# A change to a kernel

A Trainium2 kernel in Tile for eight cores. Each change is traced through the code before it is run; then its result is given, and at the end why.

## The inputs

From the reference program:

~~~python
kernel_name = 'mk_conv_seq_d2_conv_nchw512_r2_a267be'
~~~

The reference program's inputs, by name, type and shape, before any split over the cores:

~~~text
x: bfloat16 [8, 256, 32, 32]
L0_conv_gamma: bfloat16 [256]
L0_conv_beta: bfloat16 [256]
L0_conv_w_qkv: bfloat16 [768, 256]
L0_conv_b_qkv: bfloat16 [768]
L0_conv_w_proj: bfloat16 [256, 256]
L0_conv_b_proj: bfloat16 [256]
L1_conv_gn_w: bfloat16 [256]
L1_conv_gn_b: bfloat16 [256]
L1_conv_qkv_w: bfloat16 [768, 256]
L1_conv_proj_w: bfloat16 [256, 256]
L1_conv_proj_b: bfloat16 [256]
~~~

## The kernel

This version passes the check below.

~~~python
import numpy as np
from concourse import bass, mybir
F32 = mybir.dt.float32
BF16 = mybir.dt.bfloat16
F16 = mybir.dt.float16
I32 = mybir.dt.int32
ACT = mybir.ActivationFunctionType
ALU = mybir.AluOpType
AX = mybir.AxisListType
ET = mybir.EngineType
S = 1024
H = 512
SCALE = float(1.0 / np.sqrt(32.0))
EPS = 1e-5
MROW = 64.0
SAFE = 0.0
RUNS = [(0, 256, 0), (256, 256, 0), (0, 512, 1), (0, 512, 2), (0, 512, 3),
        (512, 512, 0), (512, 512, 1), (512, 512, 2), (512, 256, 3), (768, 256, 3)]
PROJ0 = {4: (0, 512), 8: (512, 256), 9: (768, 256)}
def input_shard_spec():
    return {"x": (("core_a", "core_b", "hbm"), None, None, None)}
class Obj:
    pass
def kernel(tc, ins, outs):
    nc = tc.nc
    out = outs[0]
    ctxs = []
    def enter(cm, keep=True):
        p = cm.__enter__()
        if keep:
            ctxs.append(cm)
        return p
    const = enter(tc.sbuf_pool(name="const", bufs=1))
    work = enter(tc.sbuf_pool(name="work", bufs=1))
    small = enter(tc.sbuf_pool(name="small", bufs=3))
    ppool = enter(tc.sbuf_pool(name="pp", bufs=10))
    abspool = enter(tc.sbuf_pool(name="abp", bufs=3))
    ms = tc.manual_schedule(engines={ET.PE, ET.Activation, ET.DVE})
    ms.__enter__()
    ident_d = nc.inline_tensor(np.eye(128, dtype=np.float32), name="ident_c")
    gmat = np.kron(np.eye(16, dtype=np.float32), np.full((8, 8), 1.0 / 8, np.float32))
    gmat_d = nc.inline_tensor(gmat, name="gmat_c")
    x_s = const.tile([128, 2, S], BF16, name="x_s")
    xv = ins["x"][0].rearrange("(k p) h w -> p k (h w)", p=128)
    def loads(name, wq, wp, gam, bet, bq, bp, eng):
        L = Obj()
        L.name = name
        L.wn = const.tile([128, 6, 256], BF16, name="wn" + name)
        L.wpn = const.tile([128, 2, 256], BF16, name="wpn" + name)
        eng.dma_start(out=L.wn[:], in_=wq.rearrange("(t p) k -> p t k", p=128))
        L.gbb = const.tile([128, 3, 2], BF16, name="gbb" + name)
        L.brow = None
        if bq is not None:
            L.brow = const.tile([1, 768], BF16, name="brow" + name)
            eng.dma_start(out=L.brow[:], in_=bq.rearrange("(a n) -> a n", a=1))
        eng.dma_start(out=L.wpn[:], in_=wp.rearrange("(g p) k -> p g k", p=128))
        for i, v in enumerate((gam, bet, bp)):
            eng.dma_start(out=L.gbb[:, i, :], in_=v.rearrange("(k p) -> p k", p=128))
        return L
    for k in range(2):
        for hf in range(2):
            (nc.sync if k == 0 else nc.scalar).dma_start(out=x_s[:, k, hf * H:(hf + 1) * H], in_=xv[:, k, hf * H:(hf + 1) * H])
    ident_f = const.tile([128, 128], F32, name="ident_f")
    nc.sync.dma_start(out=ident_f[:], in_=ident_d[:, :])
    gmat_s = const.tile([128, 128], F32, name="gmat_s")
    L0 = loads("a", ins["L0_conv_w_qkv"], ins["L0_conv_w_proj"], ins["L0_conv_gamma"], ins["L0_conv_beta"],
               ins["L0_conv_b_qkv"], ins["L0_conv_b_proj"], nc.sync)
    nc.scalar.dma_start(out=gmat_s[:], in_=gmat_d[:, :])
    L1 = loads("b", ins["L1_conv_qkv_w"], ins["L1_conv_proj_w"], ins["L1_conv_gn_w"], ins["L1_conv_gn_b"],
               None, ins["L1_conv_proj_b"], nc.sync)
    nc.scalar.preload_act_table_set("natural_log_exp_and_others")
    ident = const.tile([128, 128], BF16, name="ident")
    identm = const.tile([128, 128], BF16, name="identm")
    ones = const.tile([128, 32], BF16, name="ones")
    one1 = const.tile([1, 1], BF16, name="one1")
    eps_t = const.tile([128, 1], F32, name="eps_t")
    nms = [const.tile([128, 4, 128], BF16, name=f"nms{i}") for i in range(2)]
    for L in (L0, L1):
        n = L.name
        L.wqkT = const.tile([128, 2, 2, 8, 64], BF16, name="wqkT" + n)
        L.wvT = const.tile([128, 2, 256], BF16, name="wvT" + n)
        L.wpT = const.tile([128, 2, 256], BF16, name="wpT" + n)
        L.gb = const.tile([128, 3, 2], F32, name="gb" + n)
        L.bar = const.tile([1, 2, 8, 64], BF16, name="bar" + n)
        L.bvr = const.tile([1, 256], BF16, name="bvr" + n)
        L.bqk = const.tile([128, 8], F32, name="bqk" + n)
        L.be = const.tile([128, 2], F32, name="be" + n)
    nc.gpsimd.memset(L0.wqkT[:], 0.0)
    nc.gpsimd.memset(L0.bar[:], 0.0)
    nc.gpsimd.memset(L0.bar[:, 1, :, 32:33], MROW)
    nc.gpsimd.memset(one1[:], 1.0)
    nc.gpsimd.memset(eps_t[:], EPS)
    nc.gpsimd.memset(ones[:], 1.0)
    nc.gpsimd.memset(nms[0][:], 0.0)
    nc.gpsimd.memset(nms[1][:], 0.0)
    nc.gpsimd.memset(L1.wqkT[:], 0.0)
    nc.gpsimd.memset(L1.bar[:], 0.0)
    nc.gpsimd.memset(L1.bar[:, 1, :, 32:33], MROW)
    x1 = const.tile([128, 2, S], F32, name="x1")
    x2 = const.tile([128, 2, S], BF16, name="x2")
    st = const.tile([128, 2, 2, 6], F32, name="st")
    st1 = [const.tile([128, 2, 2], F32, name=f"st1_{i}") for i in range(3)]
    gmat2 = const.tile([128, 128], F32, name="gmat2")
    def prep_w(L, psum_tile, cp):
        for k in range(2):
            ps = psum_tile([128, 768], BF16)
            for t in range(6):
                nc.tensor.transpose(ps[:, 128 * t:128 * (t + 1)], L.wn[:, t, 128 * k:128 * (k + 1)], ident[:])
            v = ps[:].rearrange("p (h t c) -> p t h c", h=8, t=3)
            cp(L.wqkT[:, k, 0, :, 0:32], v[:, 0])
            cp(L.wqkT[:, k, 1, :, 0:32], v[:, 1])
            cp(L.wvT[:, k].rearrange("p (h c) -> p h c", c=32), v[:, 2])
    def prep_p(L, psum_tile, cp):
        ps = psum_tile([128, 2, 2, 128], BF16)
        for k in range(2):
            for g in range(2):
                nc.tensor.transpose(ps[:, k, g], L.wpn[:, g, 128 * k:128 * (k + 1)], ident[:])
        cp(L.wpT[:].rearrange("p k o -> p (k o)"), ps[:].rearrange("p k g o -> p (k g o)"))
    def prep_b1(L):
        nc.gpsimd.tensor_copy(L.gb[:], L.gbb[:])
        if L.brow is not None:
            v = L.brow[:].rearrange("p (h t c) -> p t h c", h=8, t=3)
            for t in range(2):
                nc.gpsimd.tensor_copy(L.bar[:, t, :, 0:32], v[:, t])
            nc.gpsimd.tensor_copy(L.bvr[:].rearrange("p (h c) -> p h c", c=32), v[:, 2])
    def prep_b2(L, psum_tile):
        ps = psum_tile([128, 16], F32)
        for t in range(2):
            for p in range(4):
                nc.tensor.matmul(ps[:, 4 * t + p:4 * t + p + 1], lhsT=L.bar[:, t, 2 * p:2 * p + 2, :].rearrange("p a b -> p (a b)"), rhs=one1[:], start=True, stop=True)
        if L.brow is not None:
            for g in range(2):
                nc.tensor.matmul(ps[:, 8 + g:9 + g], lhsT=L.bvr[:, 128 * g:128 * (g + 1)], rhs=one1[:], start=True, stop=True)
        nc.vector.tensor_copy(L.bqk[:], ps[:, 0:8])
        if L.brow is not None:
            L.bv = const.tile([128, 2], BF16, name="bv" + L.name)
            nc.vector.tensor_copy(L.bv[:], ps[:, 8:10])
    def prep_be(L, psum_tile):
        if L.brow is None:
            nc.vector.tensor_copy(L.be[:], L.gb[:, 2, :])
            return
        ps = psum_tile([128, 2], F32)
        for o in range(2):
            for g in range(2):
                nc.tensor.matmul(ps[:, o:o + 1], lhsT=L.wpT[:, g, 128 * o:128 * (o + 1)], rhs=L.bv[:, g:g + 1], start=(g == 0), stop=(g == 1))
        nc.vector.tensor_add(L.be[:], ps[:], L.gb[:, 2, :])
    def stats(xin, k, hf):
        nc.vector.bn_stats(st[:, k, hf], xin[:, k, hf * H:(hf + 1) * H])
    def stats_done(x0):
        mv = small.tile([128, 2, 2], F32, name="mv")
        for k in range(2):
            nc.vector.bn_aggr(mv[:, k], st[:, k])
        for k in range(2):
            nc.vector.scalar_tensor_tensor(mv[:, k, 1:2], mv[:, k, 0:1], mv[:, k, 0:1], mv[:, k, 1:2], ALU.mult, ALU.add)
        return [(gmat_s, mv)]
    def group_norm(L, xin, xn, parts, psum_tile):
        pg = psum_tile([128, 2, 2], F32)
        for n_, (g, mv) in enumerate(parts):
            nc.tensor.matmul(pg[:].rearrange("p a b -> p (a b)"), lhsT=g[:], rhs=mv[:].rearrange("p a b -> p (a b)"), start=(n_ == 0), stop=(n_ == len(parts) - 1))
        mg = small.tile([128, 2, 2], F32, name="mg")
        nc.vector.tensor_copy(mg[:], pg[:])
        var = small.tile([128, 2], F32, name="var")
        nc.vector.tensor_mul(var[:], mg[:, :, 0], mg[:, :, 0])
        nc.vector.tensor_sub(var[:], mg[:, :, 1], var[:])
        nc.scalar.activation(var[:], var[:], ACT.Ln, bias=eps_t[:])
        nc.scalar.activation(var[:], var[:], ACT.Exp, scale=-0.5)
        ab = small.tile([128, 2, 2], F32, name="ab")
        t_ = small.tile([128, 2], F32, name="t_")
        nc.vector.tensor_mul(ab[:, :, 0], var[:], L.gb[:, 0, :])
        nc.vector.tensor_mul(t_[:], mg[:, :, 0], ab[:, :, 0])
        nc.vector.tensor_sub(ab[:, :, 1], L.gb[:, 1, :], t_[:])
        for hf in range(2):
            c = slice(hf * H, (hf + 1) * H)
            nc.vector.tensor_scalar(xn[:, 0, c], xin[:, 0, c], ab[:, 0, 0:1], ab[:, 0, 1:2], ALU.mult, ALU.add)
            nc.scalar.activation(xn[:, 1, c], xin[:, 1, c], ACT.Identity, scale=ab[:, 1, 0:1], bias=ab[:, 1, 1:2])
    qa = [work.tile([128, S], F16, name=f"qa{p}") for p in range(4)]
    ka = [work.tile([128, S], F16, name=f"ka{p}") for p in range(4)]
    ks = [work.tile([128, H], F16, name=f"ks{p}") for p in range(4)]
    kd = [work.tile([128, H], F16, name=f"kd{p}") for p in range(4)]
    vt = work.tile([128, 8, 256], BF16, name="vt")
    a_t = work.tile([128, 2, S], BF16, name="a_t")
    xn = work.tile([128, 2, S], F16, name="xn")
    def qk(L, p, t, hf, psum_tile, eng):
        dst = (qa if t == 0 else ka)[p]
        ps = psum_tile([128, H], F32)
        for k in range(2):
            nc.tensor.matmul(ps[:], lhsT=L.wqkT[:, k, t, 2 * p:2 * p + 2, :].rearrange("p a b -> p (a b)"), rhs=xn[:, k, hf * H:(hf + 1) * H], start=(k == 0), stop=(k == 1))
        bias = L.bqk[:, 4 * t + p:4 * t + p + 1]
        d = dst[:, hf * H:(hf + 1) * H]
        if eng is nc.scalar:
            nc.scalar.activation(d, ps[:], ACT.Identity, bias=bias)
        else:
            nc.vector.tensor_scalar(d, ps[:], bias, None, ALU.add)
    def ksd(p):
        t1, t2 = ka[p][:, 0:H], ka[p][:, H:S]
        nc.gpsimd.tensor_sub(kd[p][:], t1, t2)
        nc.gpsimd.tensor_add(ks[p][:], t1, t2)
    def vproj(L, tt, psum_tile, eng):
        ps = psum_tile([128, 2, 256], F32)
        for u in range(2):
            for k in range(2):
                nc.tensor.matmul(ps[:, u], lhsT=xn[:, k, (2 * tt + u) * 128:(2 * tt + u + 1) * 128], rhs=L.wvT[:, k, :], start=(k == 0), stop=(k == 1))
        if eng is nc.scalar:
            nc.scalar.copy(vt[:, 2 * tt:2 * tt + 2], ps[:])
        else:
            nc.vector.tensor_copy(vt[:, 2 * tt:2 * tt + 2], ps[:])
    def max_half(r, si, th, mx, mxtile):
        c0, n, p = RUNS[r]
        s0 = c0 + si * 128
        ps = mxtile([128, 2, H], F32)
        for j in range(2):
            nc.tensor.matmul(ps[:, j], lhsT=qa[p][64 * j:64 * j + 64, s0:s0 + 128], rhs=ka[p][64 * j:64 * j + 64, th * H:(th + 1) * H], start=True, stop=True)
        nc.vector.tensor_reduce(mx[:, si, :, th], ps[:], AX.X, ALU.max)
    def max_abs(r, si, mxtile):
        c0, n, p = RUNS[r]
        s0 = c0 + si * 128
        ps = mxtile([128, 2, H], F32)
        for j in range(2):
            nc.tensor.matmul(ps[:, j], lhsT=qa[p][64 * j:64 * j + 64, s0:s0 + 128], rhs=kd[p][64 * j:64 * j + 64, :], start=True, stop=True)
        ab = abspool.tile([128, 2, H], F32, name="ab_s")
        nc.scalar.activation(ab[:].rearrange("p a b -> p (a b)"), ps[:].rearrange("p a b -> p (a b)"), ACT.Abs)
        return ab
    def max_both(r, si, ab, mx, mxtile):
        c0, n, p = RUNS[r]
        s0 = c0 + si * 128
        ps = mxtile([128, 2, H], F32)
        for j in range(2):
            nc.tensor.matmul(ps[:, j], lhsT=qa[p][64 * j:64 * j + 64, s0:s0 + 128], rhs=ks[p][64 * j:64 * j + 64, :], start=True, stop=True)
        for j in range(2):
            jk = abspool.tile([128, H], BF16, name="jk")
            nc.vector.tensor_tensor_reduce(out=jk[:], in0=ps[:, j], in1=ab[:, j], scale=0.5, scalar=-3.0e38, op0=ALU.add, op1=ALU.max, accum_out=mx[:, si, j, 0:1])
    def max_fold(r, mx):
        k = RUNS[r][1] // 128
        nc.vector.tensor_max(nms[r % 2][:, 0:k, 32::64], mx[:, 0:k, :, 0], mx[:, 0:k, :, 1])
    def max_turn(r, mxtile):
        c0, n, p = RUNS[r]
        ps = mxtile([128, H], F32)
        for si in range(n // 128):
            nc.tensor.matmul(ps[:, si * 128:(si + 1) * 128], lhsT=nms[r % 2][:, si], rhs=identm[:], start=True, stop=True)
        dst = qa[p][:, c0:c0 + n]
        nc.vector.tensor_add(dst, dst, ps[:, 0:n])
    def score_mm(ps, r, i, j):
        c0, n, p = RUNS[r]
        nc.tensor.matmul(ps, lhsT=ka[p][64 * j:64 * j + 64, i * 128:(i + 1) * 128], rhs=qa[p][64 * j:64 * j + 64, c0:c0 + n], start=True, stop=True)
    def av(r, i, pt, acc):
        c0, n, p = RUNS[r]
        vo = 64 * (p % 2)
        so = 64 - vo
        for j in range(2):
            h = 2 * p + j
            nc.tensor.matmul(acc[vo + 32 * j:vo + 32 * j + 32, 0:n], lhsT=vt[:, i, 32 * h:32 * h + 32], rhs=pt[:, j, 0:n], start=(i == 0), stop=(i == 7))
        for j in range(2):
            nc.tensor.matmul(acc[so + 32 * j:so + 32 * j + 32, 0:n], lhsT=ones[:], rhs=pt[:, j, 0:n], start=(i == 0), stop=(i == 7))
    def norm(r, acc):
        c0, n, p = RUNS[r]
        vo = 64 * (p % 2)
        so = 64 - vo
        rc = small.tile([128, H], F32, name="r")
        t = rc[vo:vo + 64, 0:n]
        nc.scalar.activation(t, acc[so:so + 64, 0:n], ACT.Ln)
        nc.scalar.activation(t, t, ACT.Exp, scale=-1.0)
        def mul():
            nc.vector.tensor_mul(a_t[vo:vo + 64, p // 2, c0:c0 + n], acc[vo:vo + 64, 0:n], t)
        return mul
    def proj0(c0, n, psum_tile, acc_out):
        c = slice(c0, c0 + n)
        for o in range(2):
            ps = psum_tile([128, H], F32)
            for g in range(2):
                nc.tensor.matmul(ps[:, 0:n], lhsT=L0.wpT[:, g, 128 * o:128 * (o + 1)], rhs=a_t[:, g, c], start=(g == 0), stop=(g == 1))
            nc.vector.scalar_tensor_tensor(x1[:, o, c], ps[:, 0:n], L0.be[:, o:o + 1], x_s[:, o, c], ALU.add, ALU.add, accum_out=acc_out[:, o, 0:1])
    def square(c0, n, o, acc_out):
        sq_ = abspool.tile([128, H], BF16, name="sqj")
        nc.scalar.activation(sq_[:, 0:n], x1[:, o, c0:c0 + n], ACT.Square, accum_out=acc_out[:, o, 1:2])
    acp = nc.scalar.copy
    AVLAG = 3
    p0 = tc.psum_pool(name="psum0", bufs=3)
    pp0 = p0.__enter__()
    def sc0(shape, dt):
        return pp0.tile(shape, dt, name="sc", tag="sc")
    def mx0(shape, dt):
        return pp0.tile(shape, dt, name="mx", tag="mx", bufs=2)
    warm = const.tile([128, H], BF16, name="warm")
    nc.vector.memset(warm[:], 0.0)
    def heat(n):
        ps = pp0.tile([128, H], F32, name="acc", tag="acc", bufs=1)
        for _ in range(n):
            nc.tensor.matmul(ps[:], lhsT=warm[:, 0:128], rhs=warm[:], start=True, stop=True)
    nc.vector.tensor_copy(ident[:], ident_f[:])
    heat(10)
    for k in range(2):
        for hf in range(2):
            stats(x_s, k, hf)
    prep_w(L0, sc0, acp)
    heat(8)
    prep_b1(L0)
    group_norm(L0, x_s, xn, stats_done(x_s), mx0)
    prep_b2(L0, mx0)
    heat(5)
    qk(L0, 0, 1, 0, mx0, nc.vector)
    qk(L0, 0, 1, 1, mx0, nc.scalar)
    qk(L0, 0, 0, 0, sc0, nc.scalar)
    nc.gpsimd.tensor_scalar(identm[:], ident_f[:], -1.0 / MROW, None, ALU.mult)
    nc.gpsimd.tensor_scalar(gmat2[:], gmat_s[:], 1.0 / S, None, ALU.mult)
    NP = 10
    HEAT = 4600
    zeros = warm
    T = Obj()
    T.pe = T.act = T.dve = 0.0
    T.mode = 0
    T.hist = []
    T.sc = [0.0] * 3
    T.mx = [0.0] * 2
    T.nsc = T.nmx = 0
    MM, LAT, SW = 0.24, 0.2, 0.2
    qready = {}
    ptfree = [0.0] * 80
    ptready = {}
    pts, accs = {}, {}
    accfree = 0.0
    muls = []
    done = set()
    def pe(start, dur, mode, weight=0):
        if mode != T.mode:
            start = max(start, T.pe + SW)
            T.mode = mode
        T.pe = max(T.pe, start) + dur
        T.hist.append((T.pe, weight))
        return T.pe + LAT
    def on_act(ready, dur):
        T.act = max(T.act, ready) + dur
        return T.act + LAT
    def on_dve(ready, dur):
        T.dve = max(T.dve, ready) + dur
        return T.dve + LAT
    fl = []
    def add(name, dl, tp, ta, f):
        fl.append((name, dl, tp, ta, f))
    base = [0]
    for c0, n, p in RUNS:
        base.append(base[-1] + n // 64)
    for p in (1, 2, 3):
        d0 = base[p + 1] - 5
        for n_, (t, hf) in enumerate(((1, 0), (1, 1), (0, 0))):
            add(f"k{p}" if n_ == 2 else "", d0 + n_, 0.45, 0.57, lambda p=p, t=t, hf=hf: qk(L0, p, t, hf, sc0, nc.scalar))
        add(f"s{p}", d0 + 3, 0.0, 0.0, lambda p=p: ksd(p))
        if p == 1:
            for tt in range(4):
                add("v" if tt == 3 else "", base[2] + tt, 0.9, 0.48, lambda tt=tt: vproj(L0, tt, sc0, nc.scalar))
    for p in range(4):
        add(f"q{p}b", base[4] + p, 0.45, 0.57, lambda p=p: qk(L0, p, 0, 1, sc0, nc.scalar))
    add("", 30, 0.3, 0.5, lambda: prep_p(L0, sc0, acp))
    add("p", 31, 0.3, 0.0, lambda: prep_be(L0, sc0))
    add("", 40, 0.0, 0.0, lambda: prep_b1(L1))
    add("", 41, 1.0, 2.0, lambda: prep_w(L1, sc0, acp))
    add("", 46, 0.3, 0.5, lambda: prep_p(L1, sc0, acp))
    add("", 48, 0.3, 0.0, lambda: prep_b2(L1, sc0))
    add("", 50, 0.3, 0.0, lambda: prep_be(L1, sc0))
    ksd(0)
    NR = len(RUNS)
    msteps = []
    for r in range(NR):
        for si in range(RUNS[r][1] // 128):
            for h in range(2):
                msteps.append((r, si, h))
                if r and si == 0 and h == 1:
                    msteps.append((r - 1, "turn", 0))
    msteps.append((NR - 1, "turn", 0))
    NV = 8 * NR
    ms_ = {}
    mi = 0
    nm_issued = 0
    def flush_muls(force=False):
        nonlocal accfree
        while muls and (force or muls[0][0] <= T.dve + 0.1):
            rdy, r, f = muls.pop(0)
            f()
            accfree = on_dve(rdy, 0.07 + RUNS[r][1] / 960)
            accs.pop(r)
            if r in PROJ0:
                projs.append(r)
    projs = []
    sqs = []
    def flush_sqs(force=False):
        while sqs and (force or sqs[0][0] <= T.act):
            t, c0, n, o, st_ = sqs.pop(0)
            square(c0, n, o, st_)
            on_act(t, 0.2 + n / 1200)
    abst, absready, ksready = {}, {}, {0: 3.0}
    def want_assist(r, si):
        c0, n, p = RUNS[r]
        if si >= n // 128 or T.dve < ksready.get(p, 1e9):
            return False
        avail = 16 * len(qready) - ei
        left = 2 * (n // 128 - si) + 1
        return T.act + 0.53 * avail + 1.0 < T.dve + 1.131 * left
    def issue_m():
        nonlocal mi, nm_issued
        r, si, h = msteps[mi]
        mi += 1
        n = RUNS[r][1]
        bank = T.nmx % 2
        T.nmx += 1
        flush_muls()
        if si == "turn":
            if r == NR - 1:
                max_fold(r, ms_[r])
                on_dve(0, 0.3)
            t = pe(max(T.mx[bank], T.dve if r == NR - 1 else 0.0), 0.3, 0)
            max_turn(r, mx0)
            qready[r] = T.mx[bank] = on_dve(t, 0.07 + n / 960)
            del ms_[r]
            return
        nm_issued += 1
        if si == 0 and h == 0:
            ms_[r] = small.tile([128, 4, 2, 2], F32, name="mxs")
            nc.gpsimd.memset(ms_[r][:], -3.0e38)
            if r:
                max_fold(r - 1, ms_[r - 1])
                on_dve(0, 0.1)
        if h == 1 and want_assist(r, si + 1):
            t = pe(T.mx[bank], MM, 0, 512)
            abst[r, si + 1] = max_abs(r, si + 1, mx0)
            T.mx[bank] = absready[r, si + 1] = on_act(t, 0.904)
            bank = T.nmx % 2
            T.nmx += 1
        if (r, si) in abst:
            if h == 0:
                T.nmx -= 1
                return
            t = pe(T.mx[bank], MM, 0, 512)
            max_both(r, si, abst.pop((r, si)), ms_[r], mx0)
            T.mx[bank] = on_dve(max(t, absready[r, si]), 1.22)
        else:
            t = pe(T.mx[bank], MM, 0, 512)
            max_half(r, si, h, ms_[r], mx0)
            T.mx[bank] = on_dve(t, 1.131)
        flush_muls()
    ei = 0
    ai = 0
    def wide(j):
        return j == 0 and mi == len(msteps)
    def issue_e():
        nonlocal ei
        flush_sqs()
        v, j = divmod(ei, 2)
        ei += 1
        r, i = divmod(v, 8)
        n = RUNS[r][1]
        if wide(j):
            ei += 1
            bank = T.nmx % 2
            T.nmx += 1
            pts[v] = ppool.tile([128, 2, H], BF16, name="pt_s")
            ps = mx0([128, 2, H], F32)
            for j in range(2):
                score_mm(ps[:, j, 0:n], r, i, j)
            t = pe(max(T.mx[bank], qready[r], ptfree[v]), MM * n / 512, 0, n)
            if n == H:
                nc.scalar.activation(pts[v][:].rearrange("p a b -> p (a b)"), ps[:].rearrange("p a b -> p (a b)"), ACT.Exp, scale=SCALE)
            else:
                nc.scalar.activation(pts[v][:, :, 0:n], ps[:, :, 0:n], ACT.Exp, scale=SCALE)
            T.mx[bank] = ptready[v, 0] = ptready[v, 1] = on_act(t, 0.05 + n / 600)
            return
        bank = T.nsc % 3
        T.nsc += 1
        if j == 0:
            pts[v] = ppool.tile([128, 2, H], BF16, name="pt_s")
        ps = sc0([128, H], F32)
        score_mm(ps[:, 0:n], r, i, j)
        t = pe(max(T.sc[bank], qready[r], ptfree[v]), (MM if j == 0 else MM / 2) * n / 512, 0, n / 2)
        nc.scalar.activation(pts[v][:, j, 0:n], ps[:, 0:n], ACT.Exp, scale=SCALE)
        T.sc[bank] = ptready[v, j] = on_act(t, 0.05 + n / 1200)
    def issue_a(n):
        nonlocal ai
        for k in range(n):
            v = ai
            ai += 1
            r, i = divmod(v, 8)
            w = RUNS[r][1]
            if i == 0:
                accs[r] = pp0.tile([128, H], F32, name="acc", tag="acc", bufs=1)
            t = pe(max(ptready[v, 1], accfree if i == 0 else 0.0), MM * w / 512, 1, w)
            av(r, i, pts.pop(v), accs[r])
            if v + NP < NV:
                ptfree[v + NP] = t
            if i < 7 and k == n - 1:
                heat = min(3, max(0, int(HEAT - sum(y for x, y in T.hist if x > T.pe - 3.4)) // 512)) if T.pe + 0.5 < T.due < INF else 0
                for _ in range(heat):
                    t = pe(0.0, MM, 1, 512)
                    for c in range(4):
                        nc.tensor.matmul(accs[r][32 * c:32 * c + 32, 0:w], lhsT=zeros[:, 0:32], rhs=zeros[:, 0:w], start=False, stop=False)
            if i == 7:
                t = on_act(on_act(t, 0.05 + w / 1200), 0.093 + w / 1200)
                muls.append((t, r, norm(r, accs[r])))
    def issue_f(it):
        name, dl, tp, ta, f = it
        fl.remove(it)
        n = {"p": 1, "": 1}.get(name, 1)
        bank = T.nsc % 3
        if tp:
            T.nsc += 1
        t = pe(T.sc[bank] if tp else 0.0, tp, 0)
        f()
        if ta:
            T.sc[bank] = on_act(t, ta)
        elif tp:
            T.sc[bank] = on_dve(t, 0.08)
        done.add(name)
        if name[:1] == "s":
            ksready[int(name[1])] = max(T.act, T.dve) + 3.0
    def issue_p():
        r = projs.pop(0)
        c0, n = PROJ0[r]
        t = pe(max(T.sc), 2 * MM * n / 256, 0)
        T.nsc += 2
        st_ = st1[list(PROJ0).index(r)]
        proj0(c0, n, sc0, st_)
        t = on_dve(t, 0.13 + n / 480)
        sqs.extend((t, c0, n, o, st_) for o in range(2))
    INF = 1e9
    def av_ready():
        r = ai // 8
        if "v" not in done or ai >= ei // 2:
            return 0
        if ai % 8 == 0 and r and (muls or r in accs or (r - 1) in accs):
            return 0
        return min(3, ei // 2 - ai, 8 * r + 8 - ai)
    while mi < len(msteps) or ei < 2 * NV or ai < NV or fl or projs or muls or sqs:
        se = sm = INF
        due = INF
        pick = None
        if mi < len(msteps):
            r = msteps[mi][0]
            c0, n, p = RUNS[r]
            if (p == 0 or f"k{p}" in done) and (c0 < H or f"q{p}b" in done):
                sm = max(T.pe, T.mx[T.nmx % 2])
                due = max(sm, T.dve - LAT - MM)
                pick = issue_m
        elif muls:
            flush_muls(True)
            continue
        if ei < 2 * NV and ei // 16 in qready and ei // 2 - ai < NP:
            v = ei // 2
            se = max(T.pe, T.mx[T.nmx % 2] if wide(ei % 2) else T.sc[T.nsc % 3], qready[ei // 16], ptfree[v])
            d = max(se, T.act - LAT - MM)
            if d <= due:
                due = d
                pick = issue_e
        T.due = due
        na = av_ready()
        if fl and nm_issued >= fl[0][1]:
            issue_f(fl[0])
            continue
        if na and ei // 2 - ai >= NP - 2:
            issue_a(na)
            continue
        if not na and muls and ei // 2 - ai >= NP - 2:
            flush_muls(True)
            continue
        if na:
            w = RUNS[ai // 8][1]
            last = ptready[ai + na - 1, 1]
            while na > 1 and max(T.pe + SW, last) + na * MM * w / 512 + SW > due + 0.15:
                na -= 1
                last = ptready[ai + na - 1, 1]
            t = max(T.pe + SW, last, accfree if ai % 8 == 0 else 0.0) + na * MM * w / 512 + SW
            if t <= due + 0.15 and (na > 1 or w < H or mi == len(msteps) or t < due - 0.5 or (ai + na) % 8 == 0):
                issue_a(na)
                continue
        if projs and "p" in done and max(T.pe, max(T.sc)) + 1.2 <= due + 0.4:
            issue_p()
            continue
        if fl:
            it = fl[0]
            t = max(T.pe, T.sc[T.nsc % 3] if it[2] else 0.0) + it[2]
            if t <= due + 0.15 and T.act < T.pe + 1.2:
                issue_f(it)
                continue
        if pick is not None:
            gap = (sm if pick is issue_m else se) - T.pe
            if gap > 0.3 and ai % 8 and T.mode == 0 and sum(y for x, y in T.hist if x > T.pe - 3.4) < HEAT:
                r = ai // 8
                n = RUNS[r][1]
                for _ in range(min(4, int(gap / 0.22 * 512 / n))):
                    pe(0.0, 0.22 * n / 512, 0, n / 2)
                    nc.tensor.matmul(accs[r][:, 0:n], lhsT=zeros[0:64, 0:128], rhs=zeros[0:64, 0:n], start=False, stop=False)
            pick()
        elif projs and "p" in done:
            issue_p()
        elif fl:
            issue_f(fl[0])
        else:
            assert muls or sqs
            flush_muls(True)
            if not projs:
                flush_sqs(True)
    assert not fl and not accs and not pts
    heat(9)
    group_norm(L1, x1, xn, [(gmat2, t) for t in st1], mx0)
    p0.__exit__(None, None, None)
    p1 = tc.psum_pool(name="psum1", bufs=3, reuse_waits="tile")
    pp1 = p1.__enter__()
    def sc1(shape, dt):
        return pp1.tile(shape, dt, name="sc1", tag="sc1")
    blk = const.tile([128, 32], BF16, name="blk")
    cnt = const.tile([128, 4], F32, name="cnt")
    flag = const.tile([1, 1], I32, name="flag")
    onef = const.tile([128, 1], F32, name="onef")
    nc.gpsimd.memset(onef[:], 1.0)
    nc.gpsimd.memset(blk[:], 0.0)
    nc.gpsimd.memset(blk[0:32, 0:1], 1.0)
    nc.gpsimd.memset(blk[64:96, 1:2], 1.0)
    sq4 = const.tile([128, 2, 4, 2, 128], BF16, name="sq4")
    def qk1(p, t, hf, eng):
        qk(L1, p, t, hf, sc1, eng)
        d = (qa if t == 0 else ka)[p][:, hf * H:(hf + 1) * H]
        sq = small.tile([128, 4, 128], F32, name="sqp")
        nc.gpsimd.tensor_mul(sq[:].rearrange("p a b -> p (a b)"), d, d)
        nc.gpsimd.tensor_add(sq[:, 0:2], sq[:, 0:2], sq[:, 2:4])
        nc.gpsimd.tensor_add(sq4[:, t, p, hf], sq[:, 0], sq[:, 1])
    def bounds():
        ps = sc1([128, H], F32)
        for p in range(4):
            for t in range(2):
                nc.tensor.matmul(ps[32 * p:32 * p + 32, 256 * t:256 * t + 256], lhsT=blk[:], rhs=sq4[:, t, p].rearrange("p a b -> p (a b)"), start=True, stop=True)
        nc.vector.tensor_reduce(cnt[:, 0:2], ps[:].rearrange("p (a b) -> p a b", a=2), AX.X, ALU.max)
        nc.vector.tensor_mul(cnt[:, 2:3], cnt[:, 0:1], cnt[:, 1:2])
        nc.vector.tensor_scalar(cnt[:, 3:4], cnt[:, 2:3], (SAFE / SCALE) ** 2, None, ALU.is_le)
    def bounds2():
        ps = sc1([1, 1], F32)
        nc.tensor.matmul(ps[:], lhsT=cnt[:, 3:4], rhs=onef[:], start=True, stop=True)
        nc.vector.tensor_copy(flag[:], ps[:])
    qk1(0, 1, 0, nc.scalar)
    qk1(0, 0, 0, nc.vector)
    F = {0: lambda: qk1(0, 1, 1, nc.vector), 6: lambda: qk1(0, 0, 1, nc.vector), 41: bounds, 43: bounds2}
    for tt in range(4):
        F[1 + tt] = lambda tt=tt: vproj(L1, tt, sc1, nc.vector)
    for p in (1, 2, 3):
        for n_, (t, hf) in enumerate(((1, 0), (0, 0), (1, 1))):
            F[8 * p + 2 * n_] = lambda p=p, t=t, hf=hf: qk1(p, t, hf, nc.vector)
        F[28 + 2 * p] = lambda p=p: qk1(p, 0, 1, nc.vector)
    groups = [list(range(8))]
    ov = out.rearrange("r (k p) h w -> p r k (h w)", p=128)
    RUNS1 = [(0, (0,)), (H, (0,)), (0, (1,)), (0, (2,)), (0, (3,)), (H, (1,)), (H, (2, 3)), (H + 256, (2, 3))]
    PIECES = ((0, H), (H, 256), (H + 256, 256))
    dsts = {(c0, o): const.tile([128, 8, n], BF16, name=f"gdst{c0}_{o}") for c0, n in PIECES for o in range(2)}
    cm = tc.collective(replica_groups=groups, shared_outs=[d[:] for d in dsts.values()], sems=len(dsts))
    cc = cm.__enter__()
    recvs = dict(zip(dsts, cc.sems))
    def send(src, c0, o):
        return cc.remote_dma_broadcast_einops(dsts[c0, o][:], src[:], remote_sem=recvs[c0, o], repeat="R p f -> S p R f")
    def store(inc, c0, n, o, eng):
        dst = dsts[c0, o]
        cc.wait_inc(recvs[c0, o], inc, acquire=[dst[:]])
        eng.dma_start(out=ov[:, :, o, c0:c0 + n], in_=dst[:])
    def proj1(c0, n):
        incs = []
        for o in range(2):
            ps = sc1([128, H], F32)
            for g in range(2):
                nc.tensor.matmul(ps[:, 0:n], lhsT=L1.wpT[:, g, 128 * o:128 * (o + 1)], rhs=a_t[:, g, c0:c0 + n], start=(g == 0), stop=(g == 1))
            src = const.tile([128, n], BF16, name=f"gsrc{c0}_{o}")
            nc.vector.scalar_tensor_tensor(src[:], ps[:, 0:n], L1.be[:, o:o + 1], x1[:, o, c0:c0 + n], ALU.add, ALU.add)
            incs.append(send(src, c0, o))
        for o in range(2):
            store(incs[o], c0, n, o, nc.sync)
    def av1(r, i, pt, acc):
        c0, ps_ = RUNS1[r]
        n = H // len(ps_)
        for q, p in enumerate(ps_):
            vo = 64 * (p % 2)
            so = 64 - vo
            a = acc[:, q * n:(q + 1) * n]
            for j in range(2):
                h = 2 * p + j
                nc.tensor.matmul(a[vo + 32 * j:vo + 32 * j + 32], lhsT=vt[:, i, 32 * h:32 * h + 32], rhs=pt[:, j, q * n:(q + 1) * n], start=(i == 0 and q == 0), stop=(i == 7 and q == len(ps_) - 1))
            for j in range(2):
                nc.tensor.matmul(a[so + 32 * j:so + 32 * j + 32], lhsT=ones[:], rhs=pt[:, j, q * n:(q + 1) * n], start=(i == 0 and q == 0), stop=(i == 7 and q == len(ps_) - 1))
    def norm1(r, acc, act):
        c0, ps_ = RUNS1[r]
        n = H // len(ps_)
        rr = [small.tile([128, H], F32, name=f"r{q}") for q in range(len(ps_))]
        for step in range(3):
            for q, p in enumerate(ps_):
                vo = 64 * (p % 2)
                so = 64 - vo
                c = slice(q * n, (q + 1) * n)
                t = rr[q][vo:vo + 64, 0:n]
                if step == 0 and act:
                    nc.scalar.activation(t, acc[so:so + 64, c], ACT.Ln)
                elif step == 1 and act:
                    nc.scalar.activation(t, t, ACT.Exp, scale=-1.0)
                elif step == 1:
                    nc.vector.reciprocal(t, acc[so:so + 64, c])
                elif step == 2:
                    nc.vector.tensor_mul(a_t[vo:vo + 64, p // 2, c0:c0 + n], acc[vo:vo + 64, c], t)
    def norm_steps(r, acc):
        c0, (p,) = RUNS1[r]
        vo = 64 * (p % 2)
        so = 64 - vo
        rr = small.tile([128, H], F32, name="r0")
        for k in range(4):
            c = slice(128 * k, 128 * k + 128)
            nq.append(lambda c=c: nc.vector.reciprocal(rr[vo:vo + 64, c], acc[so:so + 64, c]))
        def last():
            nc.vector.tensor_mul(a_t[vo:vo + 64, p // 2, c0:c0 + H], acc[vo:vo + 64], rr[vo:vo + 64])
        nq.append(last)
    nq = []
    pts, accs = {}, {}
    aw = 0
    def av_unit(v):
        nonlocal aw
        r, i = divmod(aw, 8)
        if i == 0:
            accs[r] = pp1.tile([128, H], F32, name="acc1", tag="acc1", bufs=2)
        av1(r, i, pts.pop(aw), accs[r])
        aw += 1
        if i == 7:
            late.append((v + 1, r))
    def scores1(r, i, pt, kx=None):
        c0, ps_ = RUNS1[r]
        n = H // len(ps_)
        ps = sc1([128, 2, H], F32)
        for q, p in enumerate(ps_):
            for j in range(2):
                nc.tensor.matmul(ps[:, j, q * n:(q + 1) * n], lhsT=kx[64 * j:64 * j + 64] if kx is not None else ka[p][64 * j:64 * j + 64, i * 128:(i + 1) * 128], rhs=qa[p][64 * j:64 * j + 64, c0:c0 + n], start=True, stop=True)
        nc.scalar.activation(pt[:].rearrange("p a b -> p (a b)"), ps[:].rearrange("p a b -> p (a b)"), ACT.Exp, scale=SCALE)
    def redo(ne):
        for p in range(4):
            with tc.For_i(0, 8) as si:
                mx = small.tile([128, 2, 2], F32, name="mxr")
                c = bass.ds(si * 128, 128)
                qx = small.tile([128, 128], F16, name="qx")
                nc.vector.tensor_copy(qx[:], qa[p][:, c])
                for th in range(2):
                    ps = sc1([128, 2, H], F32)
                    for j in range(2):
                        nc.tensor.matmul(ps[:, j], lhsT=qx[64 * j:64 * j + 64], rhs=ka[p][64 * j:64 * j + 64, th * H:(th + 1) * H], start=True, stop=True)
                    nc.vector.tensor_reduce(mx[:, :, th], ps[:], AX.X, ALU.max)
                nc.vector.tensor_max(nms[0][:, 0, 32::64], mx[:, :, 0], mx[:, :, 1])
                ps = sc1([128, 128], F32)
                nc.tensor.matmul(ps[:], lhsT=nms[0][:, 0], rhs=identm[:], start=True, stop=True)
                nc.vector.tensor_add(qa[p][:, c], qx[:], ps[:])
        for r in range(-(-aw // 8)):
            acc = accs[r] if r in accs else sc1([128, H], F32)
            c0, ps_ = RUNS1[r]
            assert len(ps_) == 1
            p = ps_[0]
            vo = 64 * (p % 2)
            so = 64 - vo
            nc.tensor.matmul(acc[:], lhsT=warm[:, 0:128], rhs=warm[:], start=True, stop=False)
            with tc.For_i(0, min(8, aw - 8 * r)) as i:
                pt = ppool.tile([128, 2, H], BF16, name="pt_s")
                kx = small.tile([128, 128], F16, name="qx")
                nc.vector.tensor_copy(kx[:], ka[p][:, bass.ds(i * 128, 128)])
                vx = small.tile([128, 1, 64], BF16, name="vx")
                nc.vector.tensor_copy(vx[:], vt[:, bass.ds(i, 1), 64 * p:64 * p + 64])
                scores1(r, i, pt, kx)
                for j in range(2):
                    nc.tensor.matmul(acc[vo + 32 * j:vo + 32 * j + 32], lhsT=vx[:, 0, 32 * j:32 * j + 32], rhs=pt[:, j], start=False, stop=False)
                for j in range(2):
                    nc.tensor.matmul(acc[so + 32 * j:so + 32 * j + 32], lhsT=ones[:], rhs=pt[:, j], start=False, stop=False)
            if aw >= 8 * r + 8:
                nc.tensor.matmul(acc[:], lhsT=warm[:, 0:128], rhs=warm[:], start=False, stop=True)
                if r not in accs:
                    norm1(r, acc, True)
        for v in range(aw, ne):
            scores1(v // 8, v % 8, pts[v])
    late, prs = [], []
    PR = {4: (0, H), 6: (H, 256), 7: (H + 256, 256)}
    for v in range(64 + 20):
        if v == 44:
            rv = nc.values_load(flag[:], min_val=0, max_val=128)
        if v == 46:
            assert not F and not nq
            with tc.If(rv < 128):
                redo(v)
        if v < 64:
            r, i = divmod(v, 8)
            c0, ps_ = RUNS1[r]
            n = H // len(ps_)
            pt = ppool.tile([128, 2, H], BF16, name="pt_s")
            pts[v] = pt
            scores1(r, i, pt)
        if late and late[0][0] <= v:
            r = late.pop(0)[1]
            if r < 6:
                norm_steps(r, accs.pop(r))
            else:
                norm1(r, accs.pop(r), True)
            if r in PR:
                prs.append((v + {4: 5, 6: 2, 7: 0}[r], r))
        if v in F:
            F.pop(v)()
        if nq:
            nq.pop(0)()
        if prs and prs[0][0] <= v:
            proj1(*PR[prs.pop(0)[1]])
        if (v % 2 and v > 5) or v >= 52:
            for _ in range(2 if v < 63 else 8):
                if aw <= min(v, 63) - (3 if v < 52 else 2 if v < 63 else 0) and not (aw % 8 == 0 and len(accs) > 1):
                    av_unit(v)
    assert not F and not prs and not nq
    assert aw == 64 and not late
    cm.__exit__(None, None, None)
    p1.__exit__(None, None, None)
    ms.__exit__(None, None, None)
    for cm in reversed(ctxs):
        cm.__exit__(None, None, None)
~~~

## The check

Each version is built for the chip and then run in the instruction-level simulator with its race detector on. The run must end, and the outputs must be finite and agree with the reference within bounds. A version can fail by a data race, a semaphore race, a deadlock, NaN or inf, wrong values, a read of memory that it has not written, or a refusal by the build. The simulator fills memory that was never written with NaN and refuses most reads of bytes that still belong to an earlier tile. Tile gives a tile its slot at its first write; tiles of one tag take their slots in the order in which the code first writes them, while other ready work may be reordered; a deadlock over slots is found when the kernel is built.

## Change 1, to the kernel above

~~~diff
--- before.py
+++ after.py
@@ -725,7 +725,9 @@
         for q, p in enumerate(ps_):
             for j in range(2):
                 nc.tensor.matmul(ps[:, j, q * n:(q + 1) * n], lhsT=kx[64 * j:64 * j + 64] if kx is not None else ka[p][64 * j:64 * j + 64, i * 128:(i + 1) * 128], rhs=qa[p][64 * j:64 * j + 64, c0:c0 + n], start=True, stop=True)
-        nc.scalar.activation(pt[:].rearrange("p a b -> p (a b)"), ps[:].rearrange("p a b -> p (a b)"), ACT.Exp, scale=SCALE)
+        nc.scalar.activation(pt[:].rearrange("p a b -> p (a b)"), ps[:].rearrange("p a b -> p (a b)"), ACT.Exp, scale=SCALE, bias=b83[:])
+    b83 = const.tile([128, 1], F32, name='b83')
+    nc.gpsimd.memset(b83[:], 83.0)
     def redo(ne):
         for p in range(4):
             with tc.For_i(0, 8) as si:
~~~

### Trace

1. Hunk one, line one: the Exp in `scores1` gains `bias=b83[:]`. It reads `ps` (tag "sc1", `[128, 2, H]` F32, two PSUM banks) and writes `pt` (BF16, SBUF), as before. Line two: a new const tile `b83`, `[128, 1]` F32, 4 bytes per partition before padding, set to 83.0 by GpSimd. No tag, semaphore, bank or loop bound changes.

2. Is `b83` bound and written before use? `scores1` names it in its body, but its first call is in the `v` loop, below `nc.gpsimd.memset(b83[:], 83.0)`. All 128 partitions are written, and Tile adds the GpSimd to ScalarE wait. Closed.

3. Is the operand legal? A `[128, 1]` F32 bias in SBUF has the form of `bias=eps_t[:]` in `group_norm`; the Trainium skill allows scale and bias as immediates or per-partition pointers, applied as `fma(x, scale, bias)`. The function stays Exp, so the table set stays. The memset targets SBUF. The growth is too small for a space sum. Closed.

4. Does a constant bias cancel? Every `pt` element gains the factor e^83, about 1.1e37. In `av1` both the value rows and the `ones` rows gain it, and `norm1` or `norm_steps` divides one by the other. Algebraically it cancels. The question is range: the F32 and BF16 limit is about 3.4e38, e^88.72, so only a factor e^5.72, about 305, remains.

5. First pass, v = 0 to 45. `qk(L1, ...)` writes `qa` with slot 32 of each head at zero, since only `L1.bar[:, 1, :, 32:33]` is MROW. No maximum is subtracted yet. Run 0, p = 0: eight trips of i, each adding 128 keys into the denominator through `lhsT=ones[:]`, 1024 keys in all. With scores near zero the denominator is 1024 * 1.1e37 = 1.1e40, over the limit by about 33. More exactly, the sum is at least 1024 e^83 e^(mean scaled score), so it stays finite only for rows whose mean is below about -1.2. Any single scaled score above 5.72 makes `pt` itself inf.

6. Where does that inf go? With zero scores, the fourth chunk (512 keys, 5.7e39) and even the first (128 keys, 1.4e39) already exceed 3.4e38. Run 0 finishes before v = 44, so `norm_steps` runs `nc.vector.reciprocal` on inf, giving 0, and then multiplies it by the value rows. Inf value rows would give NaN in `a_t`; finite ones give 0.

7. Does `redo` erase this? `SAFE = 0.0` makes the bound `is_le` 0 false on rows with positive products, so the flag is below 128 and `tc.If(rv < 128)` is taken at v = 46. `redo` subtracts row maxima from `qa`, restarts each begun accumulator with `start=True, stop=False` over zero `warm`, rewrites finished `a_t`, and rewrites outstanding `pts`. `start=True` overwrites instead of adding, so stale inf does not persist. The first-pass overflow is repaired in the data, but only after inf has appeared on the way.

8. Is the second pass finite? `redo` calls the same biased `scores1`, and so do v = 46 to 63. The largest term is now about e^83, so the denominator is e^83 times the sum of exp(s - max), between 1 and 1024. It overflows once that sum exceeds 305. A flat row approaches 1024. For normal scores of deviation sigma over 1024 keys the sum is near 1024 exp(sigma²/2 - 3.2 sigma): about 70 at 1.0, about 235 at 0.5, about 410 at 0.3. The weight scales are in the undisplayed reference inputs, so this overflow is possible and not settled; flat rows among 8192 per core make it more likely.

9. Remaining places: for r = 6 and 7, and in `redo` for finished runs, `norm1(..., True)` takes Ln and Exp of the denominator; an inf there gives no usable inverse. Accumulator slots, `proj1`, broadcasts and stores are unchanged. No race or cycle is added.

10. Weighing: inf in the first-pass denominators follows for nearly any score distribution and comes first, ahead of the flag; overflow after `redo` is possible on flat rows and would reach the output. Against this stands that `redo` rewrites the data, which helps only if transient inf is tolerated and every row's sum stays under 305. The forecast is a failure by inf or NaN.

Verdict before the run: it produces NaN or inf (chance of passing: 23 in 100).

### Result

The version produced NaN or inf.

~~~text
concourse.bass_interp.WorkerFailure: Worker process crashed during simulation: 1 (exit code 1), 2 (exit code 1), 3 (exit code 1), 4 (exit code 1), 5 (exit code 1), 6 (exit code 1), 7 (exit code 1), 8 (exit code 1)
Worker 1 raised bass_rust.NonfiniteError: dt.float32@sc1_1868_set:[[1024, 128], [1, 1024]]_acted has 1 nonfinite elements, 0.000762939453125%
(The other workers' errors are in this exception's `raised`, and on stderr.)
~~~

## Trying a fix

Step 5 found it: a scaled score above 5.72 makes the Exp result inf. The message's 1 nonfinite element of `sc1_1868`, 128 x 1024, is such an activation output, set off by `nc.gpsimd.memset(b83[:], 83.0)`. The repair must lower that constant, leaving float32 headroom for unshifted scores and their sums.

~~~diff
--- before.py
+++ after.py
@@ -728,5 +728,5 @@
         nc.scalar.activation(pt[:].rearrange("p a b -> p (a b)"), ps[:].rearrange("p a b -> p (a b)"), ACT.Exp, scale=SCALE, bias=b83[:])
     b83 = const.tile([128, 1], F32, name='b83')
-    nc.gpsimd.memset(b83[:], 83.0)
+    nc.gpsimd.memset(b83[:], 8.0)
     def redo(ne):
         for p in range(4):
~~~

With 8.0 the Exp stays finite up to a scaled score near 80, and a sum of 1024 terms up to about 73. After `redo` the sum is at most about 1024 e^8, or 3.1e6, safe for Ln and reciprocal. The common factor still cancels. No slot, wait or size changes. The remaining risk is unshifted scores far above 5.72 or a small rounding difference, and both look unlikely since the kernel without bias passes. Chance of passing: 95 in 100.

The patched version passed the check.

The run confirms that 8.0 keeps every checked value finite and the outputs within bounds; the patched version was not run on a chip. It cures the overflow and keeps the cancelling bias, but gives up the size of 83, and the name `b83` no longer fits. Subtracting row maxima before the first pass could also bound the argument, though at 83.0 it would leave the denominators open.

## Why change 1 failed

Exp runs on `scale=SCALE` times the score plus the bias, and the F32 result is checked before any division. Without the bias, the unshifted first pass had the whole range to 88.72. The message names no pass, but after `redo` the largest argument is about 83, so the reported element belongs to the pass before it.

On a chip this inf would be overwritten, because `redo` rebuilds begun accumulators with `start=True` and rewrites pending `pts`. Whether flat rows at 83.0 would overflow after `redo` is not run.

The trace in hindsight. The verdict was right, but the cause ranked first was not the one reported. Step 10 says that inf in the first-pass denominators "comes first"; the run stopped at an Exp result, the case in step 5's last sentence.

Step 4: "about 1.1e37" is false; e^83 is 1.11e36. Step 5: "1.1e40, over the limit by about 33" should be 1.14e39, over by 3.35; its mean of -1.2 is right. Step 6: "5.7e39" should be 5.7e38, and "even the first (128 keys, 1.4e39)" is false: 1.4e38 is finite, and at zero scores the third chunk, 4.3e38, is the first to exceed.

The result settles that the check does not tolerate a transient inf in an Exp result. Step 8's flat rows stay open at 83.0; in the patched version their sum, about 1024 e^8, is far inside the range.

To carry over. When a constant bias is added to an Exp whose scores have no maximum subtracted, compare both the largest single argument and the logarithm of the largest sum of the exponentials with 88.72 to rule out inf before the later division, and include passes whose results are overwritten.
